# A change to a kernel

A Trainium2 kernel in raw Bass. Each change is traced through the code before it is run; then its result is given, and at the end why.

## The inputs

From the reference program:

~~~python
kernel_name = 'mk_flamingo_gated_d2_seqx_r8_4f32b3'
~~~

The reference program's inputs, by name, type and shape:

~~~text
x: float32 [16, 256, 128]
ctx_512: float32 [16, 1601, 64]
g_xattn: float32 [2]
g_ffn: float32 [2]
L0_xattn_Wk: float32 [128, 128]
L0_xattn_bk: float32 [128]
L0_xattn_Wq: float32 [128, 128]
L0_xattn_bq: float32 [128]
L0_xattn_Wv: float32 [128, 128]
L0_xattn_bv: float32 [128]
L0_xattn_Wck: float32 [64, 128]
L0_xattn_bck: float32 [128]
L0_xattn_Wcq: float32 [128, 128]
L0_xattn_bcq: float32 [128]
L0_xattn_Wcv: float32 [64, 128]
L0_xattn_bcv: float32 [128]
L0_xattn_Wp: float32 [128, 128]
L0_xattn_bp: float32 [128]
L0_ffn_norm1_w: float32 [128]
L0_ffn_w1: float32 [512, 128]
L0_ffn_act_scale: float32 [1]
L0_ffn_act_bias: float32 [1]
L0_ffn_norm2_w: float32 [512]
L0_ffn_w2: float32 [128, 512]
L1_xattn_Wq: float32 [128, 128]
L1_xattn_bq: float32 [128]
L1_xattn_Wk: float32 [64, 128]
L1_xattn_bk: float32 [128]
L1_xattn_Wv: float32 [64, 128]
L1_xattn_bv: float32 [128]
L1_xattn_Wo: float32 [128, 128]
L1_xattn_bo: float32 [128]
L1_ffn_router_w: float32 [8, 128]
L1_ffn_gate_w: float32 [8, 128, 256]
L1_ffn_gate_b: float32 [8, 256]
L1_ffn_up_w: float32 [8, 128, 256]
L1_ffn_up_b: float32 [8, 256]
L1_ffn_down_w: float32 [8, 256, 128]
L1_ffn_down_b: float32 [8, 128]
~~~

## The kernel

This version passes the check below. Parts that the changes do not touch are left out, as marked.

~~~python
from contextlib import ExitStack
import numpy as np
import concourse.bass as bass
from concourse import mybir
F32 = mybir.dt.float32
BF16 = mybir.dt.bfloat16
ALU = mybir.AluOpType
ACT = mybir.ActivationFunctionType
AX_X = mybir.AxisListType.X
P = 128
NB = 16
T = 256
QT = T // P
C = 128
H = 16
D = C // H
NK = 1601
CC = 64
# ... lines 19 to 21 left out
HID = 512
HT = HID // P
NE = 8
FF = 256
FT = FF // P
QUADS = 4
HQ = H // QUADS
PARTS = 3
TERMS = PARTS * PARTS * D
FILL = 96
ROWS = FILL + PARTS
# ... lines 33 to 43 left out
BASE = 1
# ... lines 45 to 75 left out
BESIDE = [{
    0: ["ctxT1.0", "ln2a"], 1: ["Y1.3"], 2: ["ctxT1.1", "ln2b"], 3: ["yT1"], 4: ["proj1"], 5: ["ln3a"], 8: ["xT1", "ln3b"], 10: ["qc1"], 11: ["xT2"], 12: ["router"], 13: ["val1.0"], 15: ["key1.0"],
    16: ["route1"], 17: ["val1.1"], 18: ["key1.1"], 19: ["val1.2", "route2"], 20: ["val1.3"], 21: ["key1.2"],
    22: ["route3"], 25: ["key1.3"], 26: ["prT"], 59: ["downb"]}, {
    0: ["ctxT0.0", "ln0a"], 1: ["Y0.7"], 2: ["ctxT0.1", "ln0b"], 3: ["yT0"], 4: ["key0.0"],
    5: ["proj0"], 6: ["ln1a", "xb0"], 8: ["key0.1"], 9: ["xT0", "ln1b"], 10: ["qc0"], 11: ["key0.2"], 12: ["q0"],
    13: ["quant0"], 14: ["k0"], 15: ["quant1"], 16: ["v0"], 17: ["key0.3"], 18: ["a1T"], 19: ["hid.0"], 21: ["hid.1"],
    22: ["val0.0"], 23: ["val0.1"], 24: ["val0.2"], 25: ["val0.3"], 28: ["quant2"], 29: ["quant3"], 30: ["quant4"],
    31: ["quant5"], 33: ["quant6"], 35: ["a2T.0"], 36: ["a2T.1"], 37: ["ffn"]}]
for n, slot in enumerate((27, 28, 30, 32, 33, 34, 35, 36, 38, 40, 41, 42, 43, 45, 47, 48, 49, 50, 51, 53, 55, 56, 57, 58)):
    BESIDE[0].setdefault(slot, []).append(f"{('gate', 'up', 'down')[n % 3]}{n // 3}")
for _layer in range(2):
    for _job in JOBS[_layer]:
        if _job.number:
            BESIDE[_layer].setdefault(_job.tile0 + 1, []).insert(0, f"Y{_layer}.{_job.number - 1}")
        _slot, _phase = _job.tile0 - TURN_AT, _layer
        if _slot < 0:
            _phase = 1 - _layer
# ... lines 94 to 100 stand in the diff
def maximum_steps():
    at = [[[] for _ in range(n)] for n in SLOTS]
    turn = sum(SLOTS)
    before = SLOTS[0] + JOBS[1][-1].tile0 - LEAD - turn
    order = []
    for job in JOBS[0] + JOBS[1]:
        order += [(job, n) for n in range(job.maxima)]
        if not job.cross:
            continue
# ... lines 110 to 112 left out
        loads = [vector_load(*place) for place in places]
        level = 0.0
        while sum(max(0.0, level - load) for load in loads) < len(order):
            level += 0.01
        filled = 0.0
        for place, load in zip(places, loads):
# ... lines 119 to 123 left out
        order, before = [], deadline
# ... lines 125 to 133 left out
LATE = {slot - EXPERTS_FROM + EXPERTS_TO: [n for n in names if n[0:4] in ("gate", "down") or n[0:2] == "up"]
        for slot, names in BESIDE[0].items() if slot >= EXPERTS_FROM}
LATE.update({1: ["yT1"], 2: ["proj1"], 3: ["ln3a"], 5: ["ln3b"], 6: ["xT2"], 7: ["router"], 9: ["route1"], 10: ["route2"],
             11: ["route3"], 13: ["prT"]})
LATE_OUT = SLOTS[0] - EXPERTS_FROM + EXPERTS_TO
OUT_NAMES = ("Y1.3", "yT1", "proj1", "ln3a", "ln3b", "xT2", "router", "route1", "route2", "route3", "prT", "downb", "out")
PRE1_NAMES = ("ln2a", "ln2b", "xT1", "qc1", "q3", "Q3")
FFN_NAMES = ("Y0.7", "yT0", "proj0", "ln1a", "ln1b", "a1T", "hid.0", "hid.1", "a2T.0", "a2T.1", "ffn",
             "ctx1")
PRE0_NAMES = ("ln0a", "ln0b", "xT0", "qc0", "q0", "k0", "v0", "q1", "q2", "Q0", "Q1", "Q2", "xb0", "ctx0", "x")
class Turn:
# ... lines 145 to 160 left out
    def done(self, off, scale=1, plus=0):
        if self.looped:
            return self.value(scale, scale * (off + 1) + plus)
        return scale * min(max(self.i + off + 1, 0), NB) + plus
    @staticmethod
    def in_bank(name):
        return name[0:2] not in ("ln", "xb") and name[0:5] not in ("route", "quant") or name == "router"
    def runs(self, name, phase):
        if name in OUT_NAMES or name[0:2] in ("ga", "up") or name[0:4] == "down":
# ... lines 170 to 182 left out
        if name[0] == "Y" or layer == 1:
# ... lines 184 to 201 left out
    def before(self, phase, layer, n0, n1, plus=0):
# ... lines 203 to 223 left out
            return JOBS[1 - phase][-1]
        return None
def count_done(t, phase, job, n0, n1, plus=0):
    if job.layer == phase:
        return t.before(phase, job.layer, n0, n1, plus)
    if phase == 1:
        return t.before(0, 0, n0, n1, plus)
    if t.looped:
# ... lines 232 to 238 stand in the diff
        self.then = then
    def start_turn(self, turn):
        self.turn, self.base, self.n = turn, self.base + self.n, 0
    def __call__(self, ins):
        self.n += 1
        ins.then_inc(self.sem, 1)
        v = self.base + self.n
        looped = self.turn is not None and self.turn.looped
        self.eng.wait_ge(self.sem, self.turn.i * self.per_turn + v if looped else v)
        if self.then and looped:
            self.then()
    def end_turn(self):
        if self.turn.looped:
            assert self.n == self.per_turn, ("linked steps", self.sem, self.n, self.per_turn)
            self.n *= LOOP[1] - LOOP[0]
def run_turns(eng, turn, link=None):
# ... lines 255 to 273 left out
def flamingo_gated_blocks(nc, w, x_d, ctx_d, out_d):
# ... lines 275 to 278 left out
    with ExitStack() as stack:
        def sb(name, shape, dt=F32):
            return stack.enter_context(nc.sbuf_tensor(name, shape, dt))
        def sem(name):
            return stack.enter_context(nc.semaphore(name))
# ... lines 284 to 287 left out
        index_score = sb("index_score", [P, NE])
# ... lines 289 to 307 left out
        wraw = wide_a
# ... lines 309 to 313 left out
        t2T = sb("t2T", [P, HT, C], BF16)
        ma2t = sb("ma2t", [P, 1])
        rw = sb("rw", [NE, C])
        rwT = sb("rwT", [P, NE])
        gate = sb("gate", [P, NE, FF])
        up = sb("up", [P, NE, FF])
        down = sb("down", [P, NE * FT, C])
        bias_rows = sb("bias_rows", [2 * NE * FT, P])
        bias_gu = sb("bias_gu", [P, 2 * NE * FT])
        down_b = sb("down_b", [NE, C])
# ... lines 324 to 328 left out
        KX_rows = sb("KX", [ROWS, H * NK], BF16)
        KS_rows, QS_rows = (sb(n, [ROWS, H * T], BF16) for n in ("KS", "QS"))
        QX_rows = [sb(f"QX{i}", [ROWS, H * T], BF16) for i in range(2)]
        KX, KS, QS, *QX = (rows[:, :].rearrange("r (h n) -> r h n", h=H) for rows in (KX_rows, KS_rows, QS_rows, *QX_rows))
# ... lines 333 to 368 left out
        a2T = wide_b[:, 1, :].bitcast(BF16).rearrange("p (t k q) -> p t k q", t=QT, k=HT)
        lg = sb("lg", [P, QT, NE])
        pr = sb("pr", [P, QT, NE])
        pick = sb("pick", [P, QT, NE])
        hot = sb("hot", [P, 2, QT, NE])
        rest = sb("rest", [P, QT, NE])
        wts = sb("wts", [P, QT, NE])
        r1 = sb("r1", [P, 6, QT])
        prT = wide_b[0:NE, 1, 0:T]
        tg, gb, hh = (ap.rearrange("p (t n) -> p t n", t=FT) for ap in (wide_a[:, 0, :], wide_a[:, 1, :], wide_b[:, 0, :]))
        acc = sb("acc", [P, QT, C])
        ST = [stack.enter_context(nc.psum_tensor(f"ST{i}", [P, CHUNK], F32)) for i in range(ST_RING)]
        MX = [stack.enter_context(nc.psum_tensor(f"MX{i}", [P, CHUNK], F32)) for i in range(MX_RING)]
# ... lines 382 to 387 stand in the diff
        passed = sem("passed")
        misc_full = sem("misc_full")
        misc_free = sem("misc_free")
        ctx_in, x_in, stored = sem("ctx_in"), sem("x_in"), sem("stored")
        kparts_ready = sem("kparts_ready")
        kx_in = [sem(f"kx_in{g}") for g in range(QUADS)]
        q_in = [sem(f"q_in{i}") for i in range(4)]
        qparts_ready = [sem(f"qparts_ready{i}") for i in range(4)]
        quad_scored = sem("quad_scored")
        self_scored = sem("self_scored")
        mean_ready, rstd_ready, xn_ready = ([sem(f"{n}{i}") for i in range(4)] for n in ("mean_ready", "rstd_ready", "xn_ready"))
        mx_full, mx_free = sem("mx_full"), sem("mx_free")
        nm_ready, nparts_ready = sem("nm_ready"), sem("nparts_ready")
        max_in = [sem(f"max_in{i}") for i in range(2)]
        st_full, exp_done, masked, probs_free = sem("st_full"), sem("exp_done"), sem("masked"), sem("probs_free")
        yt_ready, y_ready = sem("yt_ready"), sem("y_ready")
# ... lines 404 to 414 stand in the diff
        key_out, max_out = sem("key_out"), [sem(f"max_out{i}") for i in range(2)]
        q_out = [sem(f"q_out{i}") for i in range(4)]
        counted += [key_out, *max_out, *q_out]
        block = stack.enter_context(nc.Block())
        def stand_alone(eng):
# ... lines 420 to 425 stand in the diff
            (wcq0[:, :], w["L0_xattn_Wcq"]), (wp0[:, :], w["L0_xattn_Wp"]),
            (wq1[:, :], w["L1_xattn_Wq"]), (wo1[:, :], w["L1_xattn_Wo"]),
            (wck[0][0:CC, :], w["L0_xattn_Wck"]), (wck[0][CC:CC + 1, :], w["L0_xattn_bck"].unsqueeze(0)),
            (wcv[0][0:CC, :], w["L0_xattn_Wcv"]), (wcv[0][CC:CC + 1, :], w["L0_xattn_bcv"].unsqueeze(0)),
            (wck[1][0:CC, :], w["L1_xattn_Wk"]), (wck[1][CC:CC + 1, :], w["L1_xattn_bk"].unsqueeze(0)),
            (wcv[1][0:CC, :], w["L1_xattn_Wv"]), (wcv[1][CC:CC + 1, :], w["L1_xattn_bv"].unsqueeze(0)),
            (bias_col[:, 0:1], w["L0_xattn_bcq"].unsqueeze(1)), (bias_col[:, 1:2], w["L0_xattn_bq"].unsqueeze(1)),
            (bias_col[:, 2:3], w["L0_xattn_bk"].unsqueeze(1)), (bias_col[:, 3:4], w["L1_xattn_bq"].unsqueeze(1)),
            (bv0[:, :], w["L0_xattn_bv"].partition_broadcast(P)),
# ... lines 435 to 460 stand in the diff
            def load_context(t, layer):
                users = [name for name in ("ctxT1.1", "ctxT0.1")[:layer + 1] if name in t.position]
                hold(misc_full, t.use(users[-1]) if users else t.bank())
                b = t.value(1, 1 - layer)
                sp.dma_start(ctx[:, 0:FULL * CC], ctx_main[b]).then_inc(ctx_in, 16)
                sp.dma_start(ctx[0:TAIL, FULL * CC:KT * CC], ctx_tail[b]).then_inc(ctx_in, 16)
            def load_tokens(t):
                hold(xb_ready[0], t.done(0) + BASE)
                hold(xn_ready[0], t.done(0) + BASE)
                sp.dma_start(x0[:, :, :], x_v[t.value(1, 1)]).then_inc(x_in, 16)
            def send_keys(t, layer):
                phase = 1 - layer
                n = lambda scale, plus: t.before(phase, layer, scale, scale, plus)
                hold(kparts_ready, n(len(CHUNKS), len(CHUNKS) + BASE))
                turned = not t.looped and t.number in (FIRST, 0, NB)
                for g in range(QUADS):
                    hold(kx_in[g], n(SENT, (0 if turned else -SENT) + BASE))
                for i in range(PARTS):
                    sp.dma_start(key_rows[layer, i], kpart[i][:, :]).then_inc(key_out, 16)
            def send_quad(t, layer, g, phase):
                n = lambda scale, plus: t.before(phase, layer, scale, scale, plus)
                hold(key_out, n(16 * PARTS, 16 * PARTS + BASE))
                hold(quad_scored, n(QUADS, g + 1 + BASE))
                for i in range(PARTS):
                    src = key_rows[layer, i, g * HQ * D:(g + 1) * HQ * D, :].rearrange("(h d) n -> d h n", d=D)
                    for r in range(PARTS):
                        row = (i * PARTS + r) * D
                        sp.dma_start(KX[row:row + D, g * HQ:(g + 1) * HQ, :], src).then_inc(kx_in[g], 16)
            def send_queries(t, which):
                off = -1 if which == 3 else 1
                hold(qparts_ready[which], t.done(off) + BASE)
                hold(q_in[which], t.done(off - 1, SENT) + BASE)
                sp.dma_start(query_rows[which].rearrange("r p n -> p r n"), qpart[:, which % 3, :, :]).then_inc(q_out[which], 16)
            def take_queries(t, which):
                off = -1 if which == 3 else 1
                dst, key_side = (QX[0], QS, KS, QX[1])[which], which == 2
                hold(q_out[which], t.done(off, 16) + BASE)
                if which in (1, 2):
                    hold(self_scored, t.done(off - 1, QUADS) + BASE)
                elif t.looped or t.i + off > 0:
                    if which == 3:
                        hold(quad_scored, count_done(t, 0, JOBS[1][-1], QUADS, QUADS, 2 * QUADS + BASE))
                    else:
                        hold(quad_scored, t.before(0, 0, QUADS, QUADS, 2 * QUADS + BASE))
                for j in range(PARTS):
                    src = query_rows[which, j].rearrange("(h d) n -> d h n", d=D)
                    for i in range(PARTS):
                        row = ((j * PARTS + i) if key_side else (i * PARTS + j)) * D
                        sp.dma_start(dst[row:row + D, :, :], src).then_inc(q_in[which], 16)
            def turn(t):
                for phase in range(2):
                    for slot in range(SLOTS[phase]):
                        for name in t.sends(phase, slot):
# ... lines 514 to 525 left out
                            elif name == "out":
                                hold(misc_free, t.use("downb"))
                                sp.dma_start(out_v[t.value(1, -2)], acc[:, :, :]).then_inc(stored, 16)
            run_turns(sp, turn)
            sp.wait_ge(stored, 16 * NB + BASE)
        @block.gpsimd
        def _(pool):
            link = Link(pool, pool_step, POOL_STEPS, lambda: stand_alone(pool))
# ... lines 534 to 538 left out
            g.tensor_copy(ident_b[:, :], ident[:, :]).then_inc(pool_set, 1)
            g.affine_select(out=causal[:, P:2 * P], in_=causal[:, P:2 * P], pattern=[[-1, P]], compare_op=ALU.is_ge,
                            fill=MASKED, base=0, channel_multiplier=1).then_inc(pool_set, 1)
            g.memset(ones[:, :], 1.0).then_inc(pool_set, 1)
            g.memset(minus_half[:, :], -0.5).then_inc(pool_set, 1)
            for e in range(NE):
                m = g.memset(index_score[:, e:e + 1], float(NE - e))
            m.then_inc(pool_set, 1)
            pool.wait_ge(pool_set, 5)
            g.memset(ctxT[CC:CC + 1, :], 1.0).then_inc(pool_set, 1)
            pool.wait_ge(pool_set, 6)
            for rows in (KS_rows, *QX_rows, QS_rows):
                link(g.memset(pairs(rows, 64, FILL), 0.0))
            link(g.memset(pairs(KX_rows, FILL, ROWS), TWO_ONES))
            g.memset(KS[FILL:ROWS, :, :], 1.0).then_inc(pool_set, 1)
            pool.wait_ge(pool_set, 7)
            g.memset(VX[0][:, :, :, D:D + 1], 1.0)
            g.memset(VX[1][:, :, :, D:D + 1], 1.0).then_inc(pool_set, 1)
            g.memset(VS[:, :, :, D:D + 1], 1.0).then_inc(pool_set, 1)
            pool.wait_ge(pool_set, POOL_SET)
            pool.wait_ge(loaded, LOADED)
# ... lines 560 to 562 left out
            def hold(sem_, value):
                pool.wait_ge(sem_, value)
                stand_alone(pool)
            def rsqrt_norm(t, site):
                hold(mean_ready[site], t.done(OFF[site]) + BASE)
                link(g.tensor_scalar(rstd[:, site, :], mv[:, site, :, 1], EPS_LN, 1.0, ALU.add, ALU.mult))
                g.tensor_tensor(rstd[:, site, :], rstd[:, site, :], minus_half[:, 0:QT], ALU.pow).then_inc(rstd_ready[site], 1)
            def rsqrt_rms(t, site):
                hold(ssq_ready[site], t.done(0) + BASE)
                link(g.tensor_scalar(rms[:, site, :], ssq[:, site, :], 1.0 / (HID if site else C), EPS_NORM,
                                     ALU.mult, ALU.add))
                g.tensor_tensor(rms[:, site, :], rms[:, site, :], minus_half[:, 0:QT], ALU.pow).then_inc(rms_ready[site], 1)
            def split_keys(t, layer, c):
                at, n = CHUNKS[c]
                s = slice(at, at + n)
                hold(misc_free, t.use(f"key{layer}.{c}"))
# ... lines 579 to 581 left out
                hold(kparts_ready, t.before(1 - layer, layer, len(CHUNKS), len(CHUNKS), c + 1 + BASE))
            def split_queries(t, which):
                off = -1 if which == 3 else 1
                hold(misc_free, t.use(("qc0", "q0", "k0", "qc1")[which]))
# ... lines 586 to 589 left out
                hold(qparts_ready[which], t.done(off) + BASE)
            def split_maximum(t, phase, job):
                k = job.number % 2
                hold(nm_ready, t.before(phase, job.layer, *NJ, job.number + 1 + BASE))
                hold(max_out[k], t.before(phase, job.layer, 16 * NJ[0] // 2, 16 * NJ[1] // 2, 16 * (job.number // 2) + BASE))
# ... lines 595 to 599 left out
            def mask_probs(t, job, tile):
                k = job.tile0 + tile
                hold(exp_done, t.before(0, 0, *UNITS, HALVES * (k + 1) + ST_RING + BASE))
# ... lines 603 to 608 left out
                                channel_multiplier=-1).then_inc(masked, 1)
            def residual_bias(t, layer):
                if layer == 0:
                    hold(x_in, t.done(1, 16) + BASE)
                else:
                    hold(misc_free, t.bank())
                before = f"proj{layer}"
                if before in t.position:
                    hold(misc_free, t.use(before))
# ... lines 618 to 623 stand in the diff
                        if phase == 0 and t.attention0:
                            for job in JOBS[0]:
                                if not job.cross and job.tile0 <= slot < job.tile0 + job.tiles:
                                    mask_probs(t, job, slot - job.tile0)
                        for job, n in t.maxima(phase, slot):
                            if n == job.maxima - 1:
                                split_maximum(t, phase, job)
                        for name in t.beside(phase, slot):
                            if name[0:3] == "key":
                                split_keys(t, int(name[3]), int(name[5]))
                            elif name in ("qc0", "q0", "k0", "qc1"):
                                split_queries(t, ("qc0", "q0", "k0", "qc1").index(name))
                            elif name[0:2] == "ln" and name[3] == "a":
# ... lines 637 to 642 stand in the diff
                            if slot == 9:
                                rsqrt_rms(t, 0)
                            elif slot == 22:
                                hold(sq_ready, t.done(0) + BASE)
                                g.tensor_scalar(h2[:, :, :], h2[:, :, :], act_s[:, 0:1], act_b[:, 0:1], ALU.mult,
                                                ALU.add).then_inc(h2_ready, 1)
                            elif slot == 26:
                                rsqrt_rms(t, 1)
            run_turns(pool, turn, link)
        @block.scalar
        def _(act):
            a = nc.scalar
            link = Link(act, act_step, ACT_STEPS)
            act.sem_inc(exp_done, ST_RING)
            act.wait_ge(loaded, LOADED)
            act.wait_ge(pool_set, POOL_SET)
# ... lines 659 to 670 left out
            link(a.mul(down[:, :, :], down[:, :, :], tf_half[:, 0:1]))
            a.mul(down_b[:, :], down_b[:, :], tf[0:NE, 1:2]).then_inc(act_set, 1)
# ... lines 673 to 676 left out
            def turned(t, name, dst, src):
                filled(t, name)
                a.copy(dst, src).then_inc(misc_free, 1)
            def context(t, what, layer, c):
# ... lines 681 to 683 left out
                if what == "ctxT":
# ... lines 685 to 687 left out
                    dst = ctxT[0:CC, first:first + 2 * n].rearrange("c (k o p) -> c k o p", o=2, p=P)
                    if c:
                        a.copy(ctxT[0:CC, FULL * P:NK], MS[0:CC, n:n + TAIL])
                    for odd in range(2):
                        last = a.copy(dst[:, :, odd, :], MS[odd * CC:(odd + 1) * CC, 0:n].rearrange("c (k p) -> c k p", p=P))
# ... lines 693 to 705 left out
            def queries(t, which, name, bias):
                filled(t, name)
                user, off = ((2, 0), (3, -1), (0, 1), (1, 0))[which]
                act.wait_ge(qparts_ready[user], t.done(off) + BASE)
                user, off = ((3, -1), (1, 0), (2, 0), (0, 0))[which]
                act.wait_ge(q_out[user], t.done(off, 16) + BASE)
# ... lines 712 to 720 left out
            def hold(sem_, value):
                act.wait_ge(sem_, value)
                stand_alone(act)
            def maximum_out(t, phase, name, job):
                hold(misc_free, t.use(name))
                k = job.number % 2
                hold(max_in[k], t.before(phase, job.layer, 16 * NJ[0] // 2, 16 * NJ[1] // 2, 16 * (job.number // 2) + BASE))
                act.dma_start(max_rows[k], nT[:, k, :]).then_inc(max_out[k], 16)
            def maximum_in(t, phase, job):
                k = job.number % 2
                hold(max_out[k], t.before(phase, job.layer, 16 * NJ[0] // 2, 16 * NJ[1] // 2, 16 * (job.number // 2 + 1) + BASE))
                q = QX[job.layer] if job.cross else QS
                act.dma_start(q[FILL:ROWS, job.quad * HQ:(job.quad + 1) * HQ, :],
# ... lines 734 to 748 left out
            def turn(t):
                for phase in range(2):
                    for slot in range(SLOTS[phase]):
# ... lines 752 to 756 left out
                        for name in t.beside(phase, slot):
# ... lines 758 to 773 left out
                            elif name in ("a2T.0", "a2T.1"):
                                turned(t, name, a2T[:, int(name[4]), :, :], MSB[:, 0:HID].rearrange("p (k q) -> p k q", k=HT))
                            elif name == "ln1b":
                                act.wait_ge(xn_ready[1], t.done(0) + BASE)
# ... lines 778 to 780 left out
                            elif name == "route1":
                                act.wait_ge(misc_free, t.use("router"))
                                a.activation(lg[:, :, :], lg[:, :, :], ACT.Exp).then_inc(e_ready, 1)
                            elif name == "prT":
                                turned(t, name, prT, MS[0:NE, 0:T])
                            elif name[0:4] == "gate":
                                filled(t, name)
                                for f in range(FT):
                                    n = int(name[4]) * FT + f
                                    last = a.activation(gb[:, f, :], MS[:, f * T:(f + 1) * T], ACT.Identity,
# ... lines 791 to 793 left out
                                a.activation(tg, gb, ACT.Tanh, scale=0.5).then_inc(tg_ready, 1)
# ... lines 795 to 797 left out
                        if phase == 1 and t.attention0:
                            if slot == 22:
                                act.wait_ge(misc_free, t.use("hid.1"))
                                a.activation(h2[:, :, :], hr[:, :, :], ACT.Square).then_inc(sq_ready, 1)
                            elif slot == 25:
                                act.wait_ge(h2_ready, t.done(0) + BASE)
                                for q in range(QT):
                                    sq = a.activation(hr[:, q, :], h2[:, q, :], ACT.Square, accum_out=ssq[:, 1, q:q + 1])
                                sq.then_inc(ssq_ready[1], 1)
            run_turns(act, turn, link)
        @block.vector
        def _(dve):
            v = nc.vector
# ... lines 811 to 818 stand in the diff
            link(v.reciprocal(wstat[:, 2:4], wstat[:, 0:2]))
            for i in range(2):
# ... lines 821 to 832 stand in the diff
            OFF = (1, 0, -1, -2)
            def norm_statistics(t, site):
                src = SOURCE[site]
                if site == 0:
                    dve.wait_ge(x_in, t.done(1, 16) + BASE)
                elif site == 2:
                    dve.wait_ge(misc_free, t.bank())
                else:
                    dve.wait_ge(misc_free, t.use("proj0" if site == 1 else "proj1"))
                for q in range(QT):
                    s = v.bn_stats(stats[:, site, q, :], src[:, q, :])
# ... lines 844 to 848 left out
            def normalise(t, site):
                before = {0: "xT1", 1: "xT2"}.get(site)
                dve.wait_ge(misc_full, t.use(before) if before in t.position else t.bank())
                dve.wait_ge(rstd_ready[site], t.done(OFF[site]) + BASE)
                src = SOURCE[site]
                for q in range(QT):
                    s = v.tensor_scalar(xn[:, site % 2, q, :], src[:, q, :], mv[:, site, q, 0:1], rstd[:, site, q:q + 1],
                                        ALU.subtract, ALU.mult)
                s.then_inc(xn_ready[site], 1)
            def maximum(t, phase, job, n):
# ... lines 859 to 863 left out
                else:
                    keys = (n % QT + 1) * P
                    stand_alone(dve)
                    ins = v.tensor_tensor_reduce(out=mxs[:, 0:keys], in0=bank[:, 0:keys], in1=causal[:, 2 * P - keys:2 * P],
                                                 scale=1.0, scalar=LOWEST, op0=ALU.add, op1=ALU.max,
# ... lines 869 to 874 left out
            def negate_maximum(t, phase, job):
# ... lines 876 to 882 left out
                else:
                    v.tensor_scalar(out, mx[:, k, 0:HQ * QT].rearrange("p (h t) -> p h t", t=QT), -1.0, None,
                                    ALU.mult).then_inc(nm_ready, 1)
            def divide(t, name):
# ... lines 887 to 890 left out
                dst = yx[job.layer] if job.cross else ys
                v.tensor_tensor(dst[:, :, job.quad * HQ:(job.quad + 1) * HQ, :], y[:, :, :, 0:D],
                                rden[:, :, :].unsqueeze(3).broadcast_to([P, QT, HQ, D]), ALU.mult).then_inc(misc_free, 1)
                if name == "Y0.7":
                    dve.wait_ge(misc_free, t.use(name))
                    v.tensor_tensor(yx[0][:, :, :, :], yx[0][:, :, :, :], ys[:, :, :, :], ALU.add).then_inc(y_ready, 1)
            def project(t, layer, dst):
                dve.wait_ge(misc_full, t.use(f"proj{layer}"))
                dve.wait_ge(xb_ready[layer], t.done(-2 if layer else 0) + BASE)
                v.tensor_tensor(dst[:, :, :], MS[:, 0:T].rearrange("p (t c) -> p t c", t=QT), xb[:, layer, :, :],
                                ALU.add).then_inc(misc_free, 1)
            def quantise(t, step):
                site = int(step >= 2)
                src, xh, weight = ((xn[:, 1, :, :], xh1, nw1), (h2[:, :, :], hr, nw2))[site]
                if step in (0, 2):
                    dve.wait_ge(rms_ready[site], t.done(0) + BASE)
                    for i in range(QT):
                        s = v.scalar_tensor_tensor(out=xh[:, i, :], in0=src[:, i, :], scalar=rms[:, site, i:i + 1],
                                                   in1=weight[:, :], op0=ALU.mult, op1=ALU.mult)
# ... lines 910 to 912 left out
                if step in (1, 4):
                    link(v.tensor_scalar(amax[:, site, :], amax[:, site, :], EPS_Q, None, ALU.max))
                    link(v.reciprocal(qs[:, site, :], amax[:, site, :]))
                    link(v.tensor_scalar(qs[:, site, :], qs[:, site, :], 127.0, None, ALU.mult))
                    back = wstat[:, 0:1] if site == 0 else ma2t[:, 0:1]
                    v.tensor_scalar(dq[:, site, :], amax[:, site, :], 1.0 / 127.0, back, ALU.mult, ALU.mult)
                if step in (1, 5):
                    for i in range(QT):
                        s = v.tensor_scalar(xh[:, i, :], xh[:, i, :], qs[:, site, i:i + 1], MAGIC, ALU.mult, ALU.add)
                    link(s)
                if step in (1, 6):
                    q, ready = ((a1, a1_ready), (a2, a2_ready))[site]
                    v.tensor_scalar(q[:, :, :], xh[:, :, :], MAGIC, None, ALU.subtract).then_inc(ready, 1)
            def wide(ap):
                return ap.unsqueeze(2).broadcast_to([P, QT, NE])
            def logits(t):
                dve.wait_ge(misc_full, t.use("router"))
                L = MS[:, 0:QT * NE].rearrange("p (t e) -> p t e", t=QT)
                link(v.tensor_reduce(r1[:, 0, :], L, AX_X, ALU.max))
                v.tensor_tensor(lg[:, :, :], L, wide(r1[:, 0, :]), ALU.subtract).then_inc(misc_free, 1)
            def largest(n, src):
                index = index_score[:, :].unsqueeze(1).broadcast_to([P, QT, NE])
                link(v.tensor_reduce(r1[:, 3, :], src[:, :, :], AX_X, ALU.max))
                link(v.tensor_tensor(pick[:, :, :], src[:, :, :], wide(r1[:, 3, :]), ALU.is_ge))
                link(v.tensor_tensor(pick[:, :, :], pick[:, :, :], index, ALU.mult))
                link(v.tensor_reduce(r1[:, 4, :], pick[:, :, :], AX_X, ALU.max))
                link(v.tensor_tensor(hot[:, n, :, :], pick[:, :, :], wide(r1[:, 4, :]), ALU.is_equal))
            def route(t, step):
                if step == 1:
                    dve.wait_ge(e_ready, t.done(-2) + BASE)
                    link(v.tensor_reduce(r1[:, 1, :], lg[:, :, :], AX_X, ALU.add))
                    link(v.reciprocal(r1[:, 2, :], r1[:, 1, :]))
                    link(v.tensor_tensor(pr[:, :, :], lg[:, :, :], wide(r1[:, 2, :]), ALU.mult))
                elif step == 2:
                    largest(0, pr)
                    link(v.scalar_tensor_tensor(out=rest[:, :, :], in0=hot[:, 0, :, :], scalar=-2.0, in1=pr[:, :, :],
                                                op0=ALU.mult, op1=ALU.add))
                else:
                    largest(1, rest)
                    link(v.tensor_tensor(hot[:, 0, :, :], hot[:, 0, :, :], hot[:, 1, :, :], ALU.add))
                    link(v.tensor_tensor(pr[:, :, :], pr[:, :, :], hot[:, 0, :, :], ALU.mult))
                    link(v.tensor_reduce(r1[:, 1, :], pr[:, :, :], AX_X, ALU.add))
                    link(v.tensor_scalar(r1[:, 1, :], r1[:, 1, :], 1e-9, None, ALU.add))
# ... lines 956 to 963 stand in the diff
                    s = v.scalar_tensor_tensor(out=hh[:, f, :], in0=MS[:, f * T:(f + 1) * T],
                                               scalar=bias_gu[:, n:n + 1], in1=tg[:, f, :], op0=ALU.add, op1=ALU.mult)
                s.then_inc(misc_free, 1)
            def expert_out(t, e):
                if e == 0:
                    dve.wait_ge(wts_ready, t.done(-2) + BASE)
                    dve.wait_ge(stored, t.done(-3, 16) + BASE)
                else:
                    dve.wait_ge(misc_free, t.use(f"down{e - 1}"))
                dve.wait_ge(misc_full, t.use(f"down{e}"))
                src = acc if e else x3
                for q in range(QT):
                    s = v.scalar_tensor_tensor(out=acc[:, q, :], in0=MS[:, q * C:(q + 1) * C],
                                               scalar=wts[:, q, e:e + 1], in1=src[:, q, :], op0=ALU.mult, op1=ALU.add)
                s.then_inc(misc_free, 1)
            def beside(t, name):
                if name[0] == "Y":
                    divide(t, name)
                elif name[0:2] == "ln":
# ... lines 983 to 987 left out
                elif name == "v0":
                    dve.wait_ge(misc_full, t.use(name))
                    for q in range(QT):
                        s = v.tensor_tensor(VS[:, q, :, 0:D], MS[:, q * C:(q + 1) * C].rearrange("p (h d) -> p h d", d=D),
                                            bv0[:, :].rearrange("p (h d) -> p h d", d=D), ALU.add)
# ... lines 993 to 995 left out
                elif name in ("hid.0", "hid.1"):
                    q = int(name[4])
                    dve.wait_ge(misc_full, t.use(name))
                    v.tensor_scalar(hr[:, q, :], MS[:, :], 0.0, dq[:, 0, q:q + 1], ALU.max, ALU.mult).then_inc(misc_free, 1)
                elif name == "ffn":
                    dve.wait_ge(misc_full, t.use(name))
                    dve.wait_ge(xb_ready[1], t.done(-1) + BASE)
                    for q in range(QT):
                        s = v.scalar_tensor_tensor(out=x2[:, q, :], in0=MS[:, q * C:(q + 1) * C], scalar=dq[:, 1, q:q + 1],
                                                   in1=x1[:, q, :], op0=ALU.mult, op1=ALU.add)
# ... lines 1006 to 1010 left out
                elif name[0:2] == "up":
                    expert_hidden(t, int(name[2]))
                elif name == "downb":
                    dve.wait_ge(misc_free, t.use(f"down{NE - 1}"))
                    dve.wait_ge(misc_full, t.use(name))
                    v.tensor_tensor(acc[:, :, :], MS[:, 0:T].rearrange("p (t c) -> p t c", t=QT), acc[:, :, :],
                                    ALU.add).then_inc(misc_free, 1)
                elif name[0:4] == "down":
                    expert_out(t, int(name[4]))
            def turn(t):
                for phase in range(2):
                    for slot in range(SLOTS[phase]):
                        for job, n in t.maxima(phase, slot):
                            maximum(t, phase, job, n)
                        for name in t.beside(phase, slot):
                            beside(t, name)
            run_turns(dve, turn, link)
        @block.tensor
        def _(pe):
# ... lines 1030 to 1037 stand in the diff
            for i in range(2):
                for k in range(HT):
                    t_.transpose(ST[i][:, :].bitcast(BF16)[:, k * P:(k + 1) * P], wtern[:, i, k * P:(k + 1) * P], ident_b[:, :])
            t_.transpose(ST[2][:, 0:NE], rw[:, :], ident[0:NE, 0:NE])
            t_.transpose(MX[1][:, 0:2 * NE * FT], bias_rows[:, :],
# ... lines 1043 to 1048 stand in the diff
                    off = t.at(phase, job.layer)
                    if job.cross:
                        pe.wait_ge(kx_in[job.quad], t.before(phase, job.layer, SENT, SENT, SENT + BASE))
                        pe.wait_ge(q_in[3 if job.layer else 0], t.done(off, SENT) + BASE)
                    elif job.quad == 0:
                        pe.wait_ge(q_in[1], t.done(off, SENT) + BASE)
                        pe.wait_ge(q_in[2], t.done(off, SENT) + BASE)
                extra = MX_EXTRA[k] if k < MX_RING else 0
                pe.wait_ge(mx_free, t.before(phase, job.layer, *MAXIMA, k + 1 + extra + BASE))
                if job.cross:
                    j, q, c = n // (QT * 4), n // 4 % QT, n % 4
                    h, keys, at, side = job.quad * HQ + j, MXW[c], MX0[c], QX[job.layer]
                    rhs = KX[0:FILL, h, at:at + keys]
                else:
                    j, q = n // QT, n % QT
                    h, keys, side = job.quad * HQ + j, (q + 1) * P, QS
                    rhs = KS[0:FILL, h, 0:keys]
                t_.matmul(MX[k % MX_RING][:, 0:keys], side[0:FILL, h, q * P:(q + 1) * P], rhs, start=True,
# ... lines 1067 to 1083 left out
            def values(t, phase, job, tile):
# ... lines 1085 to 1089 left out
                else:
                    pe.wait_ge(masked, t.done(-1, QUADS * QT, job.quad * QT + tile + 1 + BASE))
# ... lines 1092 to 1132 left out
            def beside(t, phase, name):
# ... lines 1134 to 1143 left out
                elif name[0] == "Y":
# ... lines 1145 to 1154 left out
                elif name in ("xT0", "xT1", "xT2"):
                    site = (0, 2, 3)[int(name[2])]
                    pe.wait_ge(xn_ready[site], t.done((1, 0, -1, -2)[site]) + BASE)
# ... lines 1158 to 1161 left out
                elif name == "v0":
                    tokens_by_tile(lambda q: t_.matmul(MS[:, q * C:(q + 1) * C], xnT[:, 0, q * P:(q + 1) * P], wv0[:, :],
                                                       start=True, stop=True))
                elif name in ("yT0", "yT1"):
                    layer = int(name[2])
                    if layer == 0:
                        pe.wait_ge(y_ready, t.done(0) + BASE)
# ... lines 1169 to 1174 left out
                elif name == "a1T":
                    pe.wait_ge(a1_ready, t.done(0) + BASE)
                    tokens_by_tile(lambda q: t_.transpose(MSB[:, q * P:(q + 1) * P], a1[:, q, :], ident_b[:, :]))
                elif name in ("hid.0", "hid.1"):
                    q = int(name[4])
                    t_.matmul(MS[:, :], a1T[:, q * P:(q + 1) * P], t1T[:, :], start=True, stop=True).then_inc(misc_full, 1)
                elif name in ("a2T.0", "a2T.1"):
                    q = int(name[4])
                    pe.wait_ge(a2_ready, t.done(0) + BASE)
                    for k in range(HT):
                        last = t_.transpose(MSB[:, k * P:(k + 1) * P], a2[:, q, k * P:(k + 1) * P], ident_b[:, :])
                    last.then_inc(misc_full, 1)
                elif name == "ffn":
                    for q in range(QT):
                        for k in range(HT):
                            last = t_.matmul(MS[:, q * C:(q + 1) * C], a2T[:, q, k, :], t2T[:, k, :], start=(k == 0),
                                             stop=(k == HT - 1))
                    last.then_inc(misc_full, 1)
                elif name == "router":
                    tokens_by_tile(lambda q: t_.matmul(MS[:, q * NE:(q + 1) * NE], xnT[:, 2, q * P:(q + 1) * P], rwT[:, :],
                                                       start=True, stop=True))
                elif name == "prT":
                    pe.wait_ge(wts_ready, t.done(-2) + BASE)
                    tokens_by_tile(lambda q: t_.transpose(MS[0:NE, q * P:(q + 1) * P], wts[:, q, :], ident[:, :]))
# ... lines 1199 to 1201 left out
                elif name[0:4] == "gate" or name[0:2] == "up":
                    e = int(name[-1])
                    weight = gate if name[0] == "g" else up
                    for f in range(FT):
# ... lines 1206 to 1208 left out
                else:
                    assert name[0:4] == "down", name
                    e = int(name[4])
                    for q in range(QT):
                        for f in range(FT):
                            last = t_.matmul(MS[:, q * C:(q + 1) * C], hh[:, f, q * P:(q + 1) * P],
                                             down[:, e * FT + f, :], start=(f == 0), stop=(f == FT - 1))
# ... lines 1216 to 1244 left out
_INS = ["x", "ctx_512", "g_xattn", "g_ffn",
        "L0_xattn_Wk", "L0_xattn_bk", "L0_xattn_Wq", "L0_xattn_bq", "L0_xattn_Wv", "L0_xattn_bv",
        "L0_xattn_Wck", "L0_xattn_bck", "L0_xattn_Wcq", "L0_xattn_bcq", "L0_xattn_Wcv", "L0_xattn_bcv",
        "L0_xattn_Wp", "L0_xattn_bp", "L0_ffn_norm1_w", "L0_ffn_w1", "L0_ffn_act_scale", "L0_ffn_act_bias",
        "L0_ffn_norm2_w", "L0_ffn_w2", "L1_xattn_Wq", "L1_xattn_bq", "L1_xattn_Wk", "L1_xattn_bk",
        "L1_xattn_Wv", "L1_xattn_bv", "L1_xattn_Wo", "L1_xattn_bo", "L1_ffn_router_w", "L1_ffn_gate_w",
        "L1_ffn_gate_b", "L1_ffn_up_w", "L1_ffn_up_b", "L1_ffn_down_w", "L1_ffn_down_b"]
# ... lines 1252 to 1267 left out
~~~

## The check

Each version is built for the chip and then run in the instruction-level simulator with its race detector on. The run must end, and the outputs must be finite and agree with the reference within bounds. A version can fail by a data race, a semaphore race, a deadlock, NaN or inf, wrong values, a read of memory that it has not written, or a refusal by the build. The simulator fills memory that was never written with NaN and refuses most reads of bytes that still belong to an earlier tile. The race detector takes semaphore waits and drains, with what follows from them, as order. Queue order serves between TensorE's matmuls and transposes, except in the row-tile case below; on another engine it does not order a compute instruction's write after an earlier compute instruction's read, whatever the distance. It also counts as data races, when nothing orders them, two engines on one PSUM bank and 32-partition quadrant, reads included; two matmuls from different row tiles of one tiling mode into one bank and quadrant; and two Pool instructions in which different Q7 cores both read or both write the same 16 partitions, the cores being counted from each operand's start partition. A wait on an engine's compute instruction covers its earlier compute instructions. Most reads of SBUF or PSUM bytes last written under another tensor's name are refused, padding included.

## Change 1, to the kernel above

~~~diff
--- before.py
+++ after.py
@@ -94,7 +94,7 @@
             _slot += SLOTS[_phase]
         BESIDE[_phase].setdefault(_slot, []).insert(0, f"nT{_layer}.{_job.number}")
 def vector_load(phase, slot):
-    loads = {"ln": 1, "Y": 1, "up": 2, "down": 1, "proj": 1, "route1": 1, "route2": 2, "route3": 3, "v0": 1, "hid": 1,
+    loads = {"ln": 1, "Y": 1, "up": 1, "down": 1, "proj": 1, "route1": 1, "route2": 2, "route3": 3, "v0": 1, "hid": 1,
              "quant": 2, "ffn": 1, "downb": 1}
     return sum(next((load for start, load in loads.items() if name.startswith(start) and name != "router"), 0)
                for name in BESIDE[phase].get(slot, []))
@@ -232,7 +232,7 @@
         return t.value(n0 + n1, -2 * n1 + plus)
     b = t.i - 2
     return n0 * min(b + 2, NB) + n1 * b + plus
-DVE_STEPS, ACT_STEPS, POOL_STEPS = 56, 0, 66
+DVE_STEPS, ACT_STEPS, POOL_STEPS = 48, 0, 66
 class Link:
     def __init__(self, eng, sem, per_turn, then=None):
         self.eng, self.sem, self.per_turn, self.base, self.n, self.turn = eng, sem, per_turn, 0, 0, None
@@ -382,6 +382,7 @@
         PV = stack.enter_context(nc.psum_tensor("PV", [P, CHUNK], F32))
         MS = stack.enter_context(nc.psum_tensor("MS", [P, CHUNK], F32))
         MSB = MS[:, :].bitcast(BF16)
+        first_loaded = sem("first_loaded")
         loaded = sem("loaded")
         pool_set, dve_set, act_set, pe_set = sem("pool_set"), sem("dve_set"), sem("act_set"), sem("pe_set")
         dve_step, act_step, pool_step = sem("dve_step"), sem("act_step"), sem("pool_step")
@@ -404,11 +405,12 @@
         xb_ready = [sem(f"xb_ready{i}") for i in range(2)]
         ssq_ready, rms_ready = ([sem(f"{n}{i}") for i in range(2)] for n in ("ssq_ready", "rms_ready"))
         a1_ready, a2_ready, sq_ready, h2_ready = sem("a1_ready"), sem("a2_ready"), sem("sq_ready"), sem("h2_ready")
-        e_ready, wts_ready, tg_ready = sem("e_ready"), sem("wts_ready"), sem("tg_ready")
+        e_ready, wts_ready = sem("e_ready"), sem("wts_ready")
+        tg_ready, silu_ready = sem("tg_ready"), sem("silu_ready")
         counted = [misc_full, misc_free, ctx_in, x_in, stored, kparts_ready, *kx_in, *q_in, *qparts_ready, quad_scored,
                    self_scored, *mean_ready, *rstd_ready, *xn_ready, mx_full, mx_free, nm_ready, nparts_ready, *max_in,
                    st_full, exp_done, masked, probs_free, yt_ready, y_ready, *xb_ready, *ssq_ready, *rms_ready, a1_ready,
-                   a2_ready, sq_ready, h2_ready, e_ready, wts_ready, tg_ready]
+                   a2_ready, sq_ready, h2_ready, e_ready, wts_ready, tg_ready, silu_ready]
         key_rows = nc.dram_tensor("key_rows", [2, PARTS, P, NK], BF16, kind="Internal").ap()
         query_rows = nc.dram_tensor("query_rows", [4, PARTS, P, T], BF16, kind="Internal").ap()
         max_rows = nc.dram_tensor("max_rows", [2, PARTS * HQ, T], BF16, kind="Internal").ap()
@@ -420,6 +422,13 @@
             eng.sem_inc(passed, 1)
         def pairs(rows, first, end):
             return rows[first:end, :].bitcast(F32)
+        first_loads = [
+            (wraw[:, 0, :].rearrange("p (t d) -> p t d", t=HT), w["L0_ffn_w1"].rearrange("(t p) d -> p t d", p=P)),
+            (wraw[:, 1, :], w["L0_ffn_w2"]),
+            (rw[:, :], w["L1_ffn_router_w"]),
+            (bias_rows[0:NE * FT, :], w["L1_ffn_gate_b"].rearrange("e (t p) -> (e t) p", p=P)),
+            (bias_rows[NE * FT:2 * NE * FT, :], w["L1_ffn_up_b"].rearrange("e (t p) -> (e t) p", p=P)),
+        ]
         loads = [
             (gx[:, :], w["g_xattn"].partition_broadcast(P)), (gf[:, :], w["g_ffn"].partition_broadcast(P)),
             (wq0[:, :], w["L0_xattn_Wq"]), (wk0[:, :], w["L0_xattn_Wk"]), (wv0[:, :], w["L0_xattn_Wv"]),
@@ -435,26 +444,22 @@
             (bp[0][:, :], w["L0_xattn_bp"].partition_broadcast(P)), (bp[1][:, :], w["L1_xattn_bo"].partition_broadcast(P)),
             (nw1[:, :], w["L0_ffn_norm1_w"].partition_broadcast(P)), (nw2[:, :], w["L0_ffn_norm2_w"].partition_broadcast(P)),
             (act_s[:, :], w["L0_ffn_act_scale"].partition_broadcast(P)), (act_b[:, :], w["L0_ffn_act_bias"].partition_broadcast(P)),
-            (wraw[:, 0, :].rearrange("p (t d) -> p t d", t=HT), w["L0_ffn_w1"].rearrange("(t p) d -> p t d", p=P)),
-            (wraw[:, 1, :], w["L0_ffn_w2"]),
-            (rw[:, :], w["L1_ffn_router_w"]),
             (gate[:, :, :], w["L1_ffn_gate_w"].rearrange("e d f -> d e f")),
             (up[:, :, :], w["L1_ffn_up_w"].rearrange("e d f -> d e f")),
             (down[:, :, :], w["L1_ffn_down_w"].rearrange("e (t p) d -> p (e t) d", p=P)),
-            (bias_rows[0:NE * FT, :], w["L1_ffn_gate_b"].rearrange("e (t p) -> (e t) p", p=P)),
-            (bias_rows[NE * FT:2 * NE * FT, :], w["L1_ffn_up_b"].rearrange("e (t p) -> (e t) p", p=P)),
             (down_b[:, :], w["L1_ffn_down_b"]),
         ]
-        LOADED = 16 * len(loads)
+        FIRST_LOADED, LOADED = 16 * len(first_loads), 16 * len(loads)
         POOL_SET, DVE_SET, ACT_SET, PE_SET = 9, 6, 4, 2
         SENT = 16 * PARTS * PARTS
         @block.sync
         def _(sp):
+            for dst, src in first_loads:
+                sp.dma_start(dst, src).then_inc(first_loaded, 16)
+            for dst, src in loads:
+                sp.dma_start(dst, src).then_inc(loaded, 16)
             for s in counted:
                 sp.sem_inc(s, BASE)
-            for dst, src in loads:
-                sp.dma_start(dst, src).then_inc(loaded, 16)
-            sp.wait_ge(pool_set, POOL_SET)
             def hold(sem_, value):
                 sp.wait_ge(sem_, value)
                 stand_alone(sp)
@@ -618,6 +623,9 @@
                 src = x2 if layer else x0
                 bb = bp[layer][:, :].unsqueeze(1).broadcast_to([P, QT, C])
                 g.tensor_tensor(xb[:, layer, :, :], src[:, :, :], bb, ALU.add).then_inc(xb_ready[layer], 1)
+            def silu(t, e):
+                hold(tg_ready, t.done(-3, NE, e + 1 + BASE))
+                g.scalar_tensor_tensor(out=tg, in0=tg, scalar=1.0, in1=gb, op0=ALU.add, op1=ALU.mult).then_inc(silu_ready, 1)
             def turn(t):
                 for phase in range(2):
                     for slot in range(SLOTS[phase]):
@@ -637,6 +645,8 @@
                                 rsqrt_norm(t, int(name[2]))
                             elif name == "xb0":
                                 residual_bias(t, 0)
+                            elif name[0:4] == "gate":
+                                silu(t, int(name[4]))
                         if (phase, slot) == ((1, 3) if t.number == NB else (0, 6)) and t.attention1:
                             residual_bias(t, 1)
                         if phase == 1 and t.attention0:
@@ -811,8 +821,7 @@
             link = Link(dve, dve_step, DVE_STEPS)
             dve.sem_inc(mx_free, MX_RING)
             v.memset(PV[:, :], 0.0).then_inc(dve_set, 1)
-            link(v.memset(pairs(KX_rows, 64, FILL), 0.0))
-            dve.wait_ge(loaded, LOADED)
+            dve.wait_ge(first_loaded, FIRST_LOADED)
             v.tensor_reduce(wabs[:, :], wraw[:, :, :], AX_X, ALU.add, apply_absolute_value=True).then_inc(dve_set, 1)
             dve.wait_ge(pe_set, 1)
             link(v.tensor_scalar(wstat[:, 0:2], MX[0][:, 0:2], 1.0 / (HID * C), EPS_Q, ALU.mult, ALU.max))
@@ -821,12 +830,14 @@
                 link(v.tensor_scalar(wraw[:, i, :], wraw[:, i, :], wstat[:, 2 + i:3 + i], MAGIC, ALU.mult, ALU.add))
                 link(v.tensor_scalar(wraw[:, i, :], wraw[:, i, :], MAGIC, 1.0, ALU.subtract, ALU.min))
                 v.tensor_scalar(wtern[:, i, :], wraw[:, i, :], -1.0, None, ALU.max).then_inc(dve_set, 1)
+            link(v.memset(pairs(KX_rows, 64, FILL), 0.0))
             dve.wait_ge(pe_set, PE_SET)
             v.tensor_copy(t1T[:, :], ST[0][:, :].bitcast(BF16)[:, 0:HID])
             v.tensor_copy(t2T[:, :, :], ST[1][:, :].bitcast(BF16)[:, 0:HID].rearrange("p (k c) -> p k c", k=HT))
             v.tensor_copy(rwT[:, :], ST[2][:, 0:NE]).then_inc(dve_set, 1)
             v.tensor_copy(bias_gu[:, :], MX[1][:, 0:2 * NE * FT]).then_inc(dve_set, 1)
             dve.wait_ge(dve_set, DVE_SET)
+            dve.wait_ge(loaded, LOADED)
             dve.wait_ge(pool_set, POOL_SET)
             dve.wait_ge(act_set, ACT_SET)
             SOURCE = (x0, x1, x2, x3)
@@ -956,8 +967,7 @@
                     link(v.reciprocal(r1[:, 2, :], r1[:, 1, :]))
                     v.tensor_tensor(wts[:, :, :], pr[:, :, :], wide(r1[:, 2, :]), ALU.mult).then_inc(wts_ready, 1)
             def expert_hidden(t, e):
-                dve.wait_ge(tg_ready, t.done(-3, NE, e + 1 + BASE))
-                link(v.scalar_tensor_tensor(out=tg, in0=tg, scalar=1.0, in1=gb, op0=ALU.add, op1=ALU.mult))
+                dve.wait_ge(silu_ready, t.done(-3, NE, e + 1 + BASE))
                 dve.wait_ge(misc_full, t.use(f"up{e}"))
                 for f in range(FT):
                     n = NE * FT + e * FT + f
@@ -1030,8 +1040,8 @@
             t_ = nc.tensor
             pe.sem_inc(probs_free, P_RING)
             pe.sem_inc(quad_scored, QUADS)
-            pe.wait_ge(loaded, LOADED)
-            pe.wait_ge(pool_set, POOL_SET)
+            pe.wait_ge(first_loaded, FIRST_LOADED)
+            pe.wait_ge(pool_set, 3)
             pe.wait_ge(dve_set, 2)
             t_.matmul(MX[0][:, 0:2], ones[:, :], wabs[:, :], start=True, stop=True).then_inc(pe_set, 1)
             pe.wait_ge(dve_set, 4)
@@ -1043,6 +1053,8 @@
                          ident[0:2 * NE * FT, 0:2 * NE * FT]).then_inc(pe_set, 1)
             pe.wait_ge(dve_set, DVE_SET)
             pe.wait_ge(act_set, ACT_SET)
+            pe.wait_ge(pool_set, POOL_SET)
+            pe.wait_ge(loaded, LOADED)
             def maximum(t, phase, job, n):
                 k = job.mx0 + n
                 if n == 0:
~~~

### Trace

1. The diff, hunk by hunk.
- `vector_load`: weight of "up" goes from 2 to 1; touches the placement of maximum steps over slots.
- `DVE_STEPS` 56 to 48; touches the `dve_step` count per looped turn.
- New semaphore `first_loaded`.
- New semaphore `silu_ready`, added to `counted`.
- `first_loads`: five DMAs into `wraw`, `rw`, `bias_rows`.
- The same five leave `loads`; `FIRST_LOADED`, `LOADED`; on SP the `sem_inc(s, BASE)` loop moves behind the DMAs and `sp.wait_ge(pool_set, POOL_SET)` is removed.
- Pool function `silu`: `scalar_tensor_tensor` on `tg`, `gb`; waits on `tg_ready`, increments `silu_ready`.
- Pool `turn` calls `silu` at "gate" names.
- DVE start: the `KX_rows[64:96]` memset leaves, and the wait becomes `first_loaded`.
- That memset returns after the `wtern` loop; `loaded` is awaited later.
- `expert_hidden` loses its link and waits on `silu_ready`.
- PE start waits on `first_loaded` and `pool_set >= 3`.
- PE waits on `POOL_SET` and `LOADED` before its turns.

2. Counts. The link removed from `expert_hidden` ran once per expert, NE = 8: 56 − 8 = 48, which meets the assert in `end_turn`. `silu` uses `hold` and `then_inc`, no link, so `POOL_STEPS` stays 66. `FIRST_LOADED` = 16 × 5 = 80, the full count of all five DMAs. The load weight changes only how maximum steps are spread; the placing lines of `maximum_steps` are left out.

3. Legality of `silu`. `tg` and `gb` are views of `wide_a[:, 0, :]` and `wide_a[:, 1, :]`, SBUF, both starting at partition 0, fp32 scalar immediate. No PSUM operand is involved, so the rule that GpSimd cannot reach PSUM is met. Whether GpSimd accepts `scalar_tensor_tensor`, the Trainium skill does not say. This stays an open risk for the build and carries no verdict.

4. Order around `silu`. ACT writes `gb`, then `a.activation(tg, gb, ACT.Tanh, scale=0.5).then_inc(tg_ready, 1)`. In the first batch expert 0 brings `tg_ready` to BASE + 1 = 2, Pool waits for e + 1 + BASE = 2 and raises `silu_ready` to 2, which DVE awaits. Expert 7 gives 9; expert 3 of the next batch gives 8 + 4 + 1 = 13. Can ACT overwrite `gb` for e + 1 while Pool still reads it? Pool's read completes before `silu_ready`; DVE waits on it, then increments `misc_free` at "up{e}"; PE's later use of `MS` for "gate{e+1}" and ACT's `filled` follow through the bank handover, whose lines are left out. "gate" and "up" names run in the same turns by `name[0:2] in ("ga", "up")`, so the wait value carries over unchanged. Does Pool's new wait close a cycle? "gate0" is slot 27 and "up0" slot 28 of phase 0; Pool blocks at 27 on ACT's slot 27 work. Whether earlier ACT or PE work needs a later Pool step depends on lines left out.

5. PE start. The printed `pool_set` increments: `ident_b` copy, `causal` select, `ones`, `minus_half`, `index_score` (5), `ctxT` row (6), `KS` rows (7), `VX` (8), `VS` (9). That makes nine, equal to `POOL_SET`, so `ones` is the third and `ident_b` the first. The Trainium skill, GPSIMD Engine Reference, states that each core runs its queue share in order and that an instruction completes when all eight cores are done, so a count of 3 belongs to the `ones` memset and covers the `ident_b` copy. The writer of `ident` is left out, but the `ident_b` copy reads it. `rw` and `bias_rows` are under `first_loaded`; `wtern` under `dve_set >= 4`. PE's early reads are covered.

6. DVE start. `wraw` is covered by `first_loaded`. The printed start-up reads use `wraw`, `wstat`, `MX`, `ST` only. `loaded` is awaited before the turns. The moved memset is linked and precedes the fifth and sixth `dve_set` increments, so PE's `wait_ge(dve_set, DVE_SET)` covers it for PE's reads of `KX[0:FILL]`.

7. The moved memset against SP's writes. `pairs(KX_rows, 64, FILL)` writes partitions 64 to 95. `send_quad` writes `KX[row:row + D]` with row = (i·3 + r)·8; i = 2, r = 2 gives rows 64 to 71, an overlap. `send_quad` holds on `key_out`, which follows `kparts_ready`, incremented by Pool's `split_keys` after `misc_free` for "key", a use of `MS` by PE inside its turns, after `dve_set >= 6`. That chain puts the memset first.

8. The removed `sp.wait_ge(pool_set, POOL_SET)` and SP's data writes. Pool zeroes rows 64 to 95 of `KS_rows`, `QX_rows`, `QS_rows`; `take_queries` writes rows up to 71 of them. It holds on `q_out[which]`, which follows `qparts_ready`, incremented in Pool's turns after `pool.wait_ge(pool_set, POOL_SET)`. Ordered. `load_context` and `load_tokens` write `ctx` and `x0`, which no printed start-up memset touches; whether they alias another buffer is in lines left out.

9. The moved `sem_inc(s, BASE)` loop. Before, SP incremented each counted semaphore, then issued the loads; every other engine waited on `loaded`, so each BASE increment preceded every wait and every increment in the turns. Now the loop comes after the last `dma_start(...).then_inc(loaded, 16)`. `loaded` and `first_loaded` reach their counts from DMAs issued before the loop, so a wait on them says nothing of it. SP raises no other semaphore that Pool, ACT, DVE or PE await at start-up. Are the first turn's waits still met by one set of increments?

10. First use, site 0. DVE waits `x_in >= 17`, which the `load_tokens` DMA supplies after the loop in SP's stream; `mean_ready[0]`, `rstd_ready[0]` and `xn_ready[0]` descend from it and are ordered behind BASE. Likewise PE's "ctxT" use of `MS` must follow `ctx_in`, by a wait in lines left out, so the first `misc_full` increment comes after the loop. Waits for the value BASE alone, such as `hold(xb_ready[0], t.done(0) + BASE)` = 1, need an increment to pass; the competing increments descend from `x_in` or `ctx_in`.

11. Increments with no such ancestry. `act.sem_inc(exp_done, ST_RING)`, `dve.sem_inc(mx_free, MX_RING)`, `pe.sem_inc(probs_free, P_RING)` and `pe.sem_inc(quad_scored, QUADS)` were already unordered with BASE. Their first waits, such as `hold(quad_scored, n(QUADS, g + 1 + BASE))` = 2 for g = 0 on SP itself, and `pe.wait_ge(mx_free, ...)`, come after SP's loop or after waits on `kx_in` and `q_in`, DMAs issued behind it. The suspicion of step 9 narrows to a start-up wait on a counted semaphore outside these chains; `MX_EXTRA` and ACT lines 659 to 670 and 673 to 676 are left out, and none is printed.

12. Weighing. No printed line gives a fault certain on every schedule. Counts agree, and each removed wait is replaced by a chain. The riskiest new access is SP's DMA into `KX` rows 64 to 71 against the delayed memset, closed by `hold(key_out, ...)` behind PE's `wait_ge(dve_set, DVE_SET)`. Open risks, in order of being met: a build refusal of `g.scalar_tensor_tensor`, then a semaphore race on a late BASE. On the printed lines the version is expected to pass, with modest confidence.

Verdict before the run: it passes the check (chance of passing: 42 in 100).

### Result

The version was refused by the build.

~~~text
ValueError: I-2007: Engine Pool is invalid for TensorScalarPtr instruction. Must be DVE. A scalar_tensor_tensor runs only on the Vector engine (DVE), and the compiler refuses the program. Use nc.vector.scalar_tensor_tensor
  line 268, in run_turns: one(t)
  line 259, in one: turn(t)
  line 649, in turn: silu(t, int(name[4]))
  line 628, in silu: g.scalar_tensor_tensor(out=tg, in0=tg, scalar=1.0, in1=gb, op0=ALU.add, op1=ALU.mult).then_inc(silu_ready, 1)
~~~

## Trying a fix

The build refuses `g.scalar_tensor_tensor` in `silu`, because that instruction exists only on the Vector engine. Step 3 left this open. Change 1 moved the operation from `expert_hidden` on DVE to Pool with its form unchanged. A repair must compute `(tg + 1) * gb` on Pool from forms already used there, `g.tensor_scalar` and `g.tensor_tensor`. The second reads what the first writes, so a `link` must stand between them, once for each of the `NE` = 8 experts: `POOL_STEPS` becomes 66 + 8 = 74. Moving the operation back to DVE would undo the purpose of the change. The other printed `scalar_tensor_tensor` calls all use `v`.

~~~diff
--- before.py
+++ after.py
@@ -233,5 +233,5 @@
     b = t.i - 2
     return n0 * min(b + 2, NB) + n1 * b + plus
-DVE_STEPS, ACT_STEPS, POOL_STEPS = 48, 0, 66
+DVE_STEPS, ACT_STEPS, POOL_STEPS = 48, 0, 74
 class Link:
     def __init__(self, eng, sem, per_turn, then=None):
@@ -626,5 +626,6 @@
             def silu(t, e):
                 hold(tg_ready, t.done(-3, NE, e + 1 + BASE))
-                g.scalar_tensor_tensor(out=tg, in0=tg, scalar=1.0, in1=gb, op0=ALU.add, op1=ALU.mult).then_inc(silu_ready, 1)
+                link(g.tensor_scalar(tg, tg, 1.0, 1.0, ALU.add, ALU.mult))
+                g.tensor_tensor(tg, tg, gb, ALU.mult).then_inc(silu_ready, 1)
             def turn(t):
                 for phase in range(2):
~~~

Both forms already run on Pool in `rsqrt_norm` and `residual_bias`, so the build should accept them. The link orders the add before the product, and 74 meets the assert in `end_turn` if all eight "gate" names run in each looped turn, as the 56 to 48 count on DVE implies. The first refusal may have hidden a semaphore race from the later `sem_inc(s, BASE)` loop or a fault in left-out start-up lines. A pass is more likely than not. Chance of passing: 70 in 100.

The patched version passed the check.

The pass confirms that Pool builds the two-instruction form, that `POOL_STEPS` = 74 meets the assert in `end_turn`, and that no second fault of the kind the forecast feared shows in the check; it was not run on a chip. The patch cures the fault and adds no more order than its own read of `tg` needs. It gives up only the fused instruction: the work stays on Pool, and no other printed place needs mending.

## Why change 1 failed

The deciding rule is which engine accepts an instruction form, and it comes from the build's message. SBUF operands, a common start partition and a constant scalar do not help. Before the change the same call, with the same arguments, was issued as `v.scalar_tensor_tensor` in `expert_hidden`, and the engine made it legal. The build stops there, before any simulation, so no order in the program was tested by that first run.

On a chip. The build refuses this version, so no program exists and nothing reaches a chip.

The trace in hindsight. Step 3 stood on the failing line and left it without a verdict. It checked memory space and start partitions, but could not match the instruction to the engine. Step 12 ranked the refusal first among the "Open risks", then concluded "the version is expected to pass". Its sentence "No printed line gives a fault certain on every schedule" is false: the `g.scalar_tensor_tensor` line in `silu` is refused whatever the schedule.

The printed code pointed the other way. Every printed `scalar_tensor_tensor` of the passing kernel is issued on `v`, while the printed Pool block uses only `tensor_copy`, `affine_select`, `memset`, `tensor_scalar` and `tensor_tensor`. An instruction new to that engine, met at build time, should have outweighed the start-up questions of steps 5 to 11.

The counts of steps 2 and 5 hold: 48 links on DVE, 80 for `FIRST_LOADED`, nine `pool_set` increments. The patched version keeps the late `sp.sem_inc(s, BASE)` loop, the shorter start-up waits and the handover through `silu_ready`, and it passes. The semaphore race feared in steps 9 to 12 is thus not reported, and the order argued in step 4 agrees with the run, with `silu` in two instructions.

To carry over. When a change moves an instruction from DVE to Pool, check first that Pool accepts that instruction, before tracing its semaphores. `scalar_tensor_tensor` is refused on any engine but DVE, even with SBUF operands and a constant scalar. Where the work should stay on Pool, its operands are in SBUF and Pool accepts both operations, split it into `tensor_scalar` and `tensor_tensor`, with a link between them and the step count raised to match.
